# Completion waits at the end of the Activation queue in the two-layer Chebyshev-hop and graph-attention kernel

A Trainium2 kernel in raw Bass, reviewed for correctness before it was run.

## The reference

~~~python
import numpy as np
import jax
import jax.numpy as jnp
def _softmax(x, axis=-1):
    return jax.nn.softmax(x, axis=axis)
def _gelu(x):
    return jax.nn.gelu(x, approximate=True)
def _silu(x):
    return jax.nn.silu(x)
def _sigmoid(x):
    return jax.nn.sigmoid(x)
def _layernorm(x, axis=-1, eps=1e-05):
    m = jnp.mean(x, axis=axis, keepdims=True)
    v = jnp.var(x, axis=axis, keepdims=True)
    return (x - m) / jnp.sqrt(v + eps)
def _scatter_add(tgt, idx, src, axis=0):
    return tgt.at[idx].add(src)
def _segment_sum(src, seg, n):
    return jax.ops.segment_sum(src, seg, n)
kernel_name = 'mk_adj_resnorm_d2_adj_r2_614c04'
def setup_inputs(seed: int=0):
    np.random.seed(seed)
    _w = jnp.asarray
    def _rec_inputs():
        import jax
        import jax.numpy as jnp
        _gk = jax.random.key(seed)
        x = 7.22e-05 + 1 * jax.random.normal(jax.random.fold_in(_gk, 1), (8, 1024, 128), jnp.float32)
        _a = jax.random.bernoulli(jax.random.fold_in(_gk, 2), 0.00195312, (1024, 1024))
        _a = jnp.logical_or(_a, jnp.swapaxes(_a, -1, -2))
        _a = jnp.logical_or(_a, jnp.eye(1024, dtype=bool))
        _af = _a.astype(jnp.float32)
        _af = _af * jax.random.uniform(jax.random.fold_in(_gk, 3), (1024, 1024), jnp.float32, 0.05, 0.000976562)
        adj = _af
        return (x, adj)
    x, adj = _rec_inputs()
    def _L0_gnn_setup():
        import jax, jax.numpy as jnp
        import numpy as np
        B, N, F_IN, F_OUT, ORDERS = (32, 1024, 128, 128, 2)
        NUM_MATRICES = 2 * ORDERS + 1
        def _cheb_hops(x0, A, orders):
            hops = []
            x1 = jnp.einsum('bnf,nw->bwf', x0, A)
            hops.append(x1)
            xk_1, xk_2 = (x1, x0)
            for _ in range(2, orders + 1):
                x2 = 2.0 * jnp.einsum('bnf,nw->bwf', xk_1, A) - xk_2
                hops.append(x2)
                xk_1, xk_2 = (x2, xk_1)
            return hops
        key = jax.random.key(seed)
        k1, k2, k3, k4, k5 = jax.random.split(key, 5)
        X = jax.random.normal(k1, (B, N, F_IN), dtype=jnp.float32)
        A1 = jax.random.uniform(k2, (N, N), dtype=jnp.float32) * (2.0 / N)
        A2 = jax.random.uniform(k3, (N, N), dtype=jnp.float32) * (2.0 / N)
        stdv = 1.0 / np.sqrt(F_OUT)
        Theta1 = jax.random.uniform(k4, (F_IN * NUM_MATRICES, F_OUT), dtype=jnp.float32, minval=-stdv, maxval=stdv)
        bias = jax.random.uniform(k5, (F_OUT,), dtype=jnp.float32, minval=-stdv, maxval=stdv)
        return {'X': X, 'A1': A1, 'A2': A2, 'Theta1': Theta1, 'bias': bias}
    _L0_gnn_all = _L0_gnn_setup()
    _L0_gnn_in = {k: v for k, v in _L0_gnn_all.items() if k in ('Theta1', 'bias')}
    del _L0_gnn_all
    def _L1_gnn_setup():
        import jax, jax.numpy as jnp
        import numpy as np
        _NEG_INF = -1000000000.0
        ALPHA = 0.2
        key = jax.random.key(seed)
        k0, k1, k2, k3, k4 = jax.random.split(key, 5)
        B, N, F_IN, F_OUT = (8, 1024, 128, 128)
        x = jax.random.normal(k0, (B, N, F_IN), dtype=jnp.float32)
        adj = (jax.random.uniform(k1, (N, N)) < 0.02).astype(jnp.float32)
        W = jax.random.normal(k2, (F_IN, F_OUT), dtype=jnp.float32) * (1.0 / np.sqrt(F_IN))
        bound = float(np.sqrt(6.0 / (F_OUT + 1)))
        a_src = jax.random.uniform(k3, (F_OUT, 1), minval=-bound, maxval=bound, dtype=jnp.float32)
        a_dst = jax.random.uniform(k4, (F_OUT, 1), minval=-bound, maxval=bound, dtype=jnp.float32)
        return {'x': x, 'adj': adj, 'W': W, 'a_src': a_src, 'a_dst': a_dst}
    _L1_gnn_all = _L1_gnn_setup()
    _L1_gnn_in = {k: v for k, v in _L1_gnn_all.items() if k in ('W', 'a_src', 'a_dst')}
    del _L1_gnn_all
    return {'x': x, 'adj': adj, 'L0_gnn_Theta1': _L0_gnn_in['Theta1'], 'L0_gnn_bias': _L0_gnn_in['bias'], 'L1_gnn_W': _L1_gnn_in['W'], 'L1_gnn_a_src': _L1_gnn_in['a_src'], 'L1_gnn_a_dst': _L1_gnn_in['a_dst']}
def reference(x, adj, L0_gnn_Theta1, L0_gnn_bias, L1_gnn_W, L1_gnn_a_src, L1_gnn_a_dst):
    import jax
    import jax.numpy as jnp
    def _L0_gnn_ref(X, A1, A2, Theta1, bias):
        import jax, jax.numpy as jnp
        import numpy as np
        B, N, F_IN, F_OUT, ORDERS = (32, 1024, 128, 128, 2)
        NUM_MATRICES = 2 * ORDERS + 1
        def _cheb_hops(x0, A, orders):
            hops = []
            x1 = jnp.einsum('bnf,nw->bwf', x0, A)
            hops.append(x1)
            xk_1, xk_2 = (x1, x0)
            for _ in range(2, orders + 1):
                x2 = 2.0 * jnp.einsum('bnf,nw->bwf', xk_1, A) - xk_2
                hops.append(x2)
                xk_1, xk_2 = (x2, xk_1)
            return hops
        xs = [X] + _cheb_hops(X, A1, ORDERS) + _cheb_hops(X, A2, ORDERS)
        x = jnp.stack(xs, axis=2)
        b, n = (X.shape[0], X.shape[1])
        x = x.reshape(b, n, -1)
        out = jax.nn.relu(x @ Theta1 + bias)
        return out
    def _L1_gnn_ref(x, adj, W, a_src, a_dst):
        import jax, jax.numpy as jnp
        import numpy as np
        _NEG_INF = -1000000000.0
        ALPHA = 0.2
        h = jnp.einsum('bnf,fo->bno', x, W)
        N = h.shape[1]
        e_src = (h @ a_src)[..., 0]
        e_dst = (h @ a_dst)[..., 0]
        e = jax.nn.leaky_relu(e_src[:, :, None] + e_dst[:, None, :], negative_slope=ALPHA)
        adj_loops = jnp.clip(adj + jnp.eye(N, dtype=adj.dtype), 0.0, None)
        e = jnp.where(adj_loops[None, :, :] == 0, _NEG_INF, e)
        attn = jax.nn.softmax(e, axis=-1)
        attn = jnp.nan_to_num(attn, nan=0.0, posinf=0.0, neginf=0.0)
        h_prime = jnp.einsum('bij,bjo->bio', attn, h)
        return jax.nn.elu(h_prime)
    x = _layernorm(x + _L0_gnn_ref(x, adj, adj, L0_gnn_Theta1, L0_gnn_bias), axis=-1)
    x = _layernorm(x + _L1_gnn_ref(x, adj, L1_gnn_W, L1_gnn_a_src, L1_gnn_a_dst), axis=-1)
    return x
_drawn_inputs = setup_inputs
def setup_inputs(seed=0):
    import zlib
    import numpy as np
    out = dict(_drawn_inputs(seed))
    spreads = {}
    factors = {}
    for name, (base, spread) in spreads.items():
        noise = np.random.default_rng([zlib.crc32(name.encode()), seed]).standard_normal(out[name].shape)
        drawn = base * np.exp(spread * noise) if base else spread * noise
        out[name] = jnp.asarray(drawn.astype(out[name].dtype))
    for name, factor in factors.items():
        out[name] = (out[name] * factor).astype(out[name].dtype)
    return out
~~~

## The kernel before

This version failed with a semaphore race:

~~~text
SemaphoreRace: The program ends on core 0 but no engine of the core is ordered after these semaphore increments. Wait for each on core 0 before the program ends (a plain Pool drain also waits for Pool's own DMAs):
  semaphore $128 xt_in0: Activation (I-738) (incremented it to 80)
  semaphore $129 xt_in1: Activation (I-756) (incremented it to 80)
  semaphore $130 xt_in2: Activation (I-774) (incremented it to 80)
  semaphore $131 xt_in3: Activation (I-794) (incremented it to 80)
  semaphore $132 xt_in4: Activation (I-835) (incremented it to 80)
  semaphore $133 xt_in5: Activation (I-855) (incremented it to 80)
  semaphore $134 xt_in6: Activation (I-871) (incremented it to 80)
  semaphore $135 xt_in7: Activation (I-879) (incremented it to 80)
~~~

~~~python
from contextlib import ExitStack
import concourse.bass as bass
from concourse import mybir
F32, F32R, BF16, U8 = mybir.dt.float32, mybir.dt.float32r, mybir.dt.bfloat16, mybir.dt.uint8
ALU = mybir.AluOpType
ACT = mybir.ActivationFunctionType
P = 128
B, N, F = 8, 1024, 128
K = N // P
PAIR = 2
GROUPS = B // PAIR
SLOTS = 2 * K
STEPS = PAIR * K
RING = 8
HB, MB = 2, 3
BANK = 512
HW = F + 3
PVW = F + 1
PV_PER_BANK = BANK // PVW
PV_BANKS = -(-K // PV_PER_BANK)
ALPHA, EPS, MASKED = 0.2, 1e-5, -1e30
XT_TILE, D_TILE, JUNK_TILE = 3, 5, 7
MAXES = {1: (0, (0, 1)), 2: (0, (2, 3)), 3: (0, (4, 5)), 4: (0, (6, 7)), 5: (1, (0, 1, 2)), 6: (1, (3, 4, 5)), 7: (1, (6, 7))}
STEPS_IN = {slot: (2 * (slot - K), 2 * (slot - K) + 1) for slot in range(K, SLOTS)}
PV_IN = {9: (0, 1), 10: (2, 3), 11: (4, 5), 12: (6, 7), 14: (8, 9, 10), 15: (11, 12, 13), SLOTS: (14, 15)}
EPI_SLOT = 13
class Signal:
    def __init__(self, sem, per, first, unit=1):
        self.sem, self.per, self.first, self.unit = sem, per, first, unit
    def level(self, t, i):
        return (t - self.first) * (self.per * self.unit) + (i + 1) * self.unit
def wait(eng, signal, t, i, up=None):
    level = signal.level(t, i)
    if up is not None:
        if not isinstance(level, int):
            register = eng.alloc_register()
            eng.reg_mov(register, level)
            level = register
        eng.wait_ge(up, 1)
    eng.wait_ge(signal.sem, level)
    if up is not None and not isinstance(level, int):
        eng.free_register(level)
def chebyshev_then_attention(nc, x, xt, adj, adjt, theta, bias, w, wt, a_src, a_dst, ident_in, out):
    with ExitStack() as ctx:
        def sb(name, shape, dt=F32):
            return ctx.enter_context(nc.sbuf_tensor(name, shape, dt))
        def sem(name):
            return ctx.enter_context(nc.semaphore(name))
        a_hi = sb("a_hi", [P, K, N], F32R)
        a_lo = sb("a_lo", [P, K, N], F32R)
        neg = sb("neg", [P, K, N], BF16)
        mask_t = sb("mask_t", [P, K, N], U8)
        y_hi = sb("y_hi", [P, K, PAIR * F], F32R)
        y_lo = sb("y_lo", [P, K, PAIR * F], F32R)
        z_hi = sb("z_hi", [P, K, PAIR * F], F32R)
        z_lo = sb("z_lo", [P, K, PAIR * F], F32R)
        xt_sb = sb("xt_sb", [P, K, PAIR, P])
        xn = sb("xn", [P, PAIR, K, F])
        xres = sb("xres", [P, PAIR, K, F])
        haug = sb("haug", [P, PAIR, K, HW])
        rows_ab = sb("rows_ab", [P, PAIR, 2, N])
        ring = sb("ring", [P, RING, N])
        ident = sb("ident", [P, P])
        t24 = sb("t24", [P, F])
        t13 = sb("t13", [P, F])
        t0 = sb("t0", [P, F])
        w_aug = sb("w_aug", [P, F + 2])
        ones = sb("ones", [P, P], F32R)
        bias_r = sb("bias_r", [P, PAIR * F], F32R)
        minus_half = sb("minus_half", [P, 2 * K])
        stats1 = sb("stats1", [P, PAIR, 6])
        mv1 = sb("mv1", [P, K, PAIR, 2])
        rstd1 = sb("rstd1", [P, K, PAIR])
        nmr1 = sb("nmr1", [P, K, PAIR])
        stats2 = sb("stats2", [P, PAIR, K, 6])
        mv2 = sb("mv2", [P, PAIR, K, 2])
        rstd2 = sb("rstd2", [P, PAIR, K])
        nmr2 = sb("nmr2", [P, PAIR, K])
        d_col = sb("d_col", [P, PAIR, K])
        d02 = sb("d02", [P, PAIR, K])
        dmax = sb("dmax", [P, K])
        logit = sb("logit", [P, K])
        m_col = sb("m_col", [P, K])
        ab_col = sb("ab_col", [P, PAIR, 2, K])
        rsum = sb("rsum", [P, PAIR, K])
        hop_ps = ctx.enter_context(nc.psum_tensor("hop_ps", [P, HB, BANK], F32))
        misc_ps = ctx.enter_context(nc.psum_tensor("misc_ps", [P, MB, BANK], F32))
        pv_ps = ctx.enter_context(nc.psum_tensor("pv_ps", [P, PV_BANKS, BANK], F32))
        d_row = nc.dram_tensor("d_row", [PAIR, P, K], F32, kind="Internal").ap()
        ab_row = nc.dram_tensor("ab_row", [PAIR, P, 2, K], F32, kind="Internal").ap()
        consts_in, theta_in = sem("consts_in"), sem("theta_in")
        a_in = [sem(f"a_in{k}") for k in range(K)]
        at_in = [sem(f"at_in{k}") for k in range(K)]
        a_hi_done, a_lo_done, neg_done, mask_done = sem("a_hi_done"), sem("a_lo_done"), sem("neg_done"), sem("mask_done")
        theta_done, wa_mm, w_done, half_done, bias_done, dve_setup = (
            sem("theta_done"), sem("wa_mm"), sem("w_done"), sem("half_done"), sem("bias_done"), sem("dve_setup"))
        xt_in = [Signal(sem(f"xt_in{c}"), 1, 0, 16) for c in range(K)]
        x_in = Signal(sem("x_in"), 1, 0, 16)
        y_mm, y_hi_done, y_lo_done = (Signal(sem(s), K, 0) for s in ("y_mm", "y_hi_done", "y_lo_done"))
        hop_mm = Signal(sem("hop_mm"), SLOTS, 0)
        z_hi_done, z_lo_done = (Signal(sem(s), K, 0) for s in ("z_hi_done", "z_lo_done"))
        x1_done, bn1_done, mv1_done, eps1_done, rstd1_done, nmr1_done, xn_done = (
            Signal(sem(s), K, 0) for s in ("x1_done", "bn1_done", "mv1_done", "eps1_done", "rstd1_done", "nmr1_done", "xn_done"))
        tr_mm, xt_ev, h_mm, h_ev = (Signal(sem(s), K, 1) for s in ("tr_mm", "xt_ev", "h_mm", "h_ev"))
        xres_in = Signal(sem("xres_in"), PAIR, 1, 16)
        d_ready, ab_ready = (Signal(sem(s), PAIR, 1) for s in ("d_ready", "ab_ready"))
        d_out, ab_out = (Signal(sem(s), PAIR, 1, 16) for s in ("d_out", "ab_out"))
        d_in = [Signal(sem(f"d_in{b}"), 1, 1, 16) for b in range(PAIR)]
        ab_in = [Signal(sem(f"ab_in{b}"), 1, 1, 16) for b in range(PAIR)]
        max_done, logit_done, m_done = Signal(sem("max_done"), STEPS, 1), Signal(sem("logit_done"), PAIR, 1), Signal(sem("m_done"), PAIR, 1)
        t2_done, z_done, exp_done, p_done, pv_mm = (
            Signal(sem(s), STEPS, 1) for s in ("t2_done", "z_done", "exp_done", "p_done", "pv_mm"))
        rsum_done, elu_done, w_sum, y_done, bn2_done, mv2_done, eps2_done, rstd2_done, nmr2_done, out_done = (
            Signal(sem(s), PAIR, 1) for s in
            ("rsum_done", "elu_done", "w_sum", "y_done", "bn2_done", "mv2_done", "eps2_done", "rstd2_done", "nmr2_done", "out_done"))
        out_stored = Signal(sem("out_stored"), PAIR, 1, 16)
        def passes(eng, one_pass):
            one_pass(0, True, False)
            with eng.Fori(1, GROUPS) as t:
                one_pass(t, True, True)
            one_pass(GROUPS, False, True)
        def misc_free(eng, t, pos, layer0):
            prev = pos - MB
            if prev >= 2 * K:
                wait(eng, h_ev, t, prev - 2 * K)
            elif prev >= K:
                wait(eng, xt_ev, t, prev - K)
            elif prev >= 0 and layer0:
                wait(eng, y_lo_done, t, prev)
        block = ctx.enter_context(nc.Block())
        @block.sync
        def _(sp):
            for k in range(K):
                sp.dma_start(ring[:, k, :], adj[:, k, :]).then_inc(a_in[k], 16)
            for dst, src in ((ident[:], ident_in), (w_aug[:, 0:F], w)):
                sp.dma_start(dst, src).then_inc(consts_in, 16)
            sp.dma_start(xres[:, 1, 0, :], wt).then_inc(consts_in, 16)
            sp.dma_start(xres[:, 1, 1, 0:1], a_src).then_inc(consts_in, 16)
            sp.dma_start(xres[:, 1, 1, 1:2], a_dst).then_inc(consts_in, 16)
            sp.dma_start(xres[0:1, 1, 2, :], bias).then_inc(consts_in, 16)
            sp.dma_start(xres[1:2, 1, 2, :], bias).then_inc(consts_in, 16)
            sp.dma_start(xn[:], x[0]).then_inc(x_in.sem, 16)
            for k in range(K):
                sp.wait_ge(a_hi_done, k + 1)
                sp.wait_ge(a_lo_done, k + 1)
                sp.wait_ge(neg_done, k + 1)
                sp.dma_start(ring[:, k, :], adjt[:, k, :]).then_inc(at_in[k], 16)
            def one_pass(t, layer0, layer1):
                if not layer1:
                    return
                for b in range(PAIR):
                    wait(sp, d_ready, t, b)
                    sp.dma_start(d_row[b], d_col[:, b, :]).then_inc(d_out.sem, 16)
                    wait(sp, d_out, t, b)
                    sp.dma_start(ring[:, D_TILE + b, :],
                                 d_row[b].rearrange("(o p) k -> o (p k)", o=1).broadcast_to([P, N])).then_inc(d_in[b].sem, 16)
                def rows_to_all(b):
                    wait(sp, ab_ready, t, b)
                    sp.dma_start(ab_row[b], ab_col[:, b]).then_inc(ab_out.sem, 16)
                    wait(sp, ab_out, t, b)
                    sp.dma_start(rows_ab[:, b].rearrange("p a n -> p (a n)"),
                                 ab_row[b].rearrange("(o p) a k -> o (p a k)", o=1).broadcast_to([P, 2 * N])
                                 ).then_inc(ab_in[b].sem, 16)
                rows_to_all(0)
                wait(sp, xn_done, t - 1, K - 1)
                for b in range(PAIR):
                    sp.dma_start(xres[:, b], xn[:, b]).then_inc(xres_in.sem, 16)
                if layer0:
                    wait(sp, xres_in, t, PAIR - 1, theta_done)
                    wait(sp, tr_mm, t, K - 1)
                    sp.dma_start(xn[:], x[t]).then_inc(x_in.sem, 16)
                rows_to_all(1)
                wait(sp, out_stored, t, PAIR - 1, theta_done)
            passes(sp, one_pass)
        @block.gpsimd
        def _(pool):
            nc.gpsimd.memset(minus_half[:], -0.5).then_inc(half_done, 1)
            pool.wait_ge(half_done, 1)
            def rstd1_of(t, c):
                wait(pool, mv1_done, t, c, half_done)
                nc.gpsimd.tensor_scalar(rstd1[:, c, :], mv1[:, c, :, 1], EPS, 1.0, ALU.add, ALU.mult)
                nc.gpsimd.tensor_scalar(nmr1[:, c, :], mv1[:, c, :, 0], -1.0, 0.0, ALU.mult, ALU.add).then_inc(eps1_done.sem, 1)
                wait(pool, eps1_done, t, c)
                nc.gpsimd.tensor_tensor(rstd1[:, c, :], rstd1[:, c, :], minus_half[:, 0:PAIR], ALU.pow).then_inc(rstd1_done.sem, 1)
                wait(pool, rstd1_done, t, c)
                nc.gpsimd.tensor_tensor(nmr1[:, c, :], nmr1[:, c, :], rstd1[:, c, :], ALU.mult).then_inc(nmr1_done.sem, 1)
            def norm2_of(t, b):
                wait(pool, mv2_done, t, b, half_done)
                nc.gpsimd.tensor_scalar(rstd2[:, b], mv2[:, b, :, 1], EPS, 1.0, ALU.add, ALU.mult)
                nc.gpsimd.tensor_scalar(nmr2[:, b], mv2[:, b, :, 0], -1.0, 0.0, ALU.mult, ALU.add).then_inc(eps2_done.sem, 1)
                wait(pool, eps2_done, t, b)
                nc.gpsimd.tensor_tensor(rstd2[:, b], rstd2[:, b], minus_half[:, 0:K], ALU.pow).then_inc(rstd2_done.sem, 1)
                wait(pool, rstd2_done, t, b)
                nc.gpsimd.tensor_tensor(nmr2[:, b], nmr2[:, b], rstd2[:, b], ALU.mult).then_inc(nmr2_done.sem, 1)
                wait(pool, nmr2_done, t, b, half_done)
                for k in range(K):
                    last = nc.gpsimd.tensor_scalar(xres[:, b, k, :], xres[:, b, k, :], rstd2[:, b, k:k + 1], nmr2[:, b, k:k + 1],
                                                   ALU.mult, ALU.add)
                last.then_inc(out_done.sem, 1)
            def store(t, b):
                wait(pool, out_done, t, b, half_done)
                pool.dma_start(out[t - 1][:, b], xres[:, b]).then_inc(out_stored.sem, 16)
            def one_pass(t, layer0, layer1):
                for slot in range(SLOTS):
                    if layer0 and slot >= K:
                        rstd1_of(t, slot - K)
                    if layer1 and slot == EPI_SLOT + 1:
                        norm2_of(t, 0)
                    if layer1 and slot == EPI_SLOT + 2:
                        store(t, 0)
                if layer1:
                    norm2_of(t, 1)
                    store(t, 1)
            passes(pool, one_pass)
        @block.scalar
        def _(act):
            act.dma_start(xres[:, 0, 0:5, :], theta).then_inc(theta_in, 16)
            for c in range(K):
                act.dma_start(xt_sb[:, c], xt[0][:, c]).then_inc(xt_in[c].sem, 16)
            def split_a_hi(k):
                act.wait_ge(a_in[k], 16)
                nc.scalar.copy(a_hi[:, k, :], ring[:, k, :]).then_inc(a_hi_done, 1)
            for k in range(K // 2):
                split_a_hi(k)
            def copy_y_hi(t, c):
                wait(act, y_mm, t, c)
                if not (isinstance(t, int) and t == 0):
                    wait(act, hop_mm, t - 1, K - 1)
                nc.scalar.copy(y_hi[:, c, :], misc_ps[:, c % MB, 0:PAIR * F]).then_inc(y_hi_done.sem, 1)
            def copy_z_hi(t, c):
                wait(act, hop_mm, t, c)
                if not (isinstance(t, int) and t == 0):
                    wait(act, hop_mm, t - 1, SLOTS - 1)
                nc.scalar.copy(z_hi[:, c, :], hop_ps[:, c % HB, 0:PAIR * F]).then_inc(z_hi_done.sem, 1)
            def normalise0(t, c):
                wait(act, nmr1_done, t, c)
                for b in range(PAIR):
                    last = nc.scalar.activation(xn[:, b, c, :], xn[:, b, c, :], ACT.Identity,
                                                bias=nmr1[:, c, b:b + 1], scale=rstd1[:, c, b:b + 1])
                last.then_inc(xn_done.sem, 1)
                act.dma_start(xt_sb[:, c], xt[(t + 1) % GROUPS][:, c]).then_inc(xt_in[c].sem, 16)
            def second_branch(t, s):
                b, k = divmod(s, K)
                if k == 0:
                    wait(act, ab_in[b], t, 0)
                if s == 0:
                    wait(act, max_done, t, STEPS - 1)
                if s >= RING:
                    wait(act, pv_mm, t, s - RING)
                nc.scalar.activation(ring[:, s % RING, :].rearrange("p (k q) -> p k q", k=K),
                                     rows_ab[:, b].rearrange("p a n -> p (a n)").rearrange("p (q a k) -> p a k q", a=2, k=K)[:, 1],
                                     ACT.Identity, bias=d02[:, b, k:k + 1], scale=1.0).then_inc(t2_done.sem, 1)
            def exp(t, s):
                wait(act, z_done, t, s)
                nc.scalar.activation(ring[:, s % RING, :], ring[:, s % RING, :], ACT.Exp).then_inc(exp_done.sem, 1)
            def elu_parts(t, b):
                wait(act, rsum_done, t, b)
                flat = rows_ab[:, b]
                for i in range(K):
                    src = pv_ps[:, i // PV_PER_BANK, (i % PV_PER_BANK) * PVW + 1:(i % PV_PER_BANK + 1) * PVW]
                    nc.scalar.activation(flat[:, 0, i * F:(i + 1) * F], src, ACT.Relu, scale=rsum[:, b, i:i + 1])
                    last = nc.scalar.activation(flat[:, 1, i * F:(i + 1) * F], src, ACT.Exp, scale=rsum[:, b, i:i + 1])
                last.then_inc(elu_done.sem, 1)
            def one_pass(t, layer0, layer1):
                if layer0:
                    for c in range(K):
                        copy_y_hi(t, c)
                        if not layer1 and c >= K // 2:
                            split_a_hi(c)
                    if not layer1:
                        act.wait_ge(wa_mm, 1)
                        nc.scalar.copy(w_aug[:, F:F + 2], pv_ps[:, 0, 0:2]).then_inc(w_done, 1)
                if layer1:
                    for c in range(K):
                        wait(act, tr_mm, t, c)
                        nc.scalar.copy(ring[:, XT_TILE:XT_TILE + PAIR, c * P:(c + 1) * P],
                                       misc_ps[:, (K + c) % MB, 0:PAIR * P].rearrange("p (b q) -> p b q", b=PAIR)
                                       ).then_inc(xt_ev.sem, 1)
                    for i in range(K):
                        b, half = divmod(i, K // 2)
                        wait(act, h_mm, t, i)
                        nc.scalar.copy(haug[:, b, 2 * half:2 * half + 2, 1:HW],
                                       misc_ps[:, (2 * K + i) % MB, :].rearrange("p (e n) -> p e n", e=2)[:, :, 0:F + 2]
                                       ).then_inc(h_ev.sem, 1)
                for slot in range(SLOTS):
                    if layer1:
                        if slot == EPI_SLOT:
                            elu_parts(t, 0)
                        for s in STEPS_IN.get(slot, []):
                            if s == 0:
                                second_branch(t, 0)
                            if s + 1 < STEPS:
                                second_branch(t, s + 1)
                            exp(t, s)
                    if layer0 and slot < K:
                        copy_z_hi(t, slot)
                    if layer0 and slot > K:
                        normalise0(t, slot - K - 1)
                if layer0:
                    normalise0(t, K - 1)
                if layer1:
                    elu_parts(t, 1)
            passes(act, one_pass)
        @block.tensor
        def _(pe):
            pe.wait_ge(consts_in, 16 * 7)
            nc.tensor.matmul(pv_ps[:, 0, 0:2], xres[:, 1, 0, :], xres[:, 1, 1, 0:2], start=True, stop=True).then_inc(wa_mm, 1)
            pe.wait_ge(theta_done, 3)
            def transpose_x(t, c, layer0):
                wait(pe, xn_done, t - 1, c)
                misc_free(pe, t, K + c, layer0)
                for b in range(PAIR):
                    mm = nc.tensor.transpose(misc_ps[:, (K + c) % MB, b * P:(b + 1) * P], xn[:, b, c, :], ident[:])
                mm.then_inc(tr_mm.sem, 1)
            def project_h(t, i):
                b, half = divmod(i, K // 2)
                wait(pe, xt_ev, t, 2 * half + 1)
                misc_free(pe, t, 2 * K + i, True)
                for e in range(2):
                    k = 2 * half + e
                    mm = nc.tensor.matmul(misc_ps[:, (2 * K + i) % MB, e * 256:e * 256 + F + 2],
                                          ring[:, XT_TILE + b, k * P:(k + 1) * P], w_aug[:], start=True, stop=True)
                mm.then_inc(h_mm.sem, 1)
            def project_y(t, c):
                wait(pe, xt_in[c], t, 0)
                misc_free(pe, t, c, True)
                for b in range(PAIR):
                    mm = nc.tensor.matmul(misc_ps[:, c % MB, b * F:(b + 1) * F], xt_sb[:, c, b, :], t24[:],
                                          start=True, stop=True)
                mm.then_inc(y_mm.sem, 1)
            def hop(t, first, together):
                second = first >= K
                hi, lo = (z_hi, z_lo) if second else (y_hi, y_lo)
                th = t0 if second else t13
                prev = first - HB
                if prev >= K:
                    wait(pe, x1_done, t, prev - K)
                elif prev >= 0:
                    wait(pe, z_lo_done, t, prev)
                elif not (isinstance(t, int) and t == 0):
                    wait(pe, x1_done, t - 1, prev + K)
                for k in range(K):
                    if first % K == 0:
                        wait(pe, z_lo_done if second else y_lo_done, t, k)
                    if isinstance(t, int) and first == 0:
                        pe.wait_ge(a_hi_done, k + 1)
                        pe.wait_ge(a_lo_done, k + 1)
                    for slot in range(first, first + together):
                        c = slot % K
                        dst = hop_ps[:, slot % HB, 0:PAIR * F]
                        for n, (sta, mov) in enumerate(((a_hi, hi), (a_hi, lo), (a_lo, hi))):
                            last = k == K - 1 and n == 2
                            if last:
                                for b in range(PAIR):
                                    nc.tensor.matmul(dst[:, b * F:(b + 1) * F], xt_sb[:, c, b, :], th[:],
                                                     start=False, stop=False)
                                if second:
                                    nc.tensor.matmul(dst, ones[:], bias_r[:], start=False, stop=False)
                            mm = nc.tensor.matmul(dst, sta[:, k, c * P:(c + 1) * P], mov[:, k, :],
                                                  start=(k == 0 and n == 0), stop=last)
                        if k == K - 1:
                            mm.then_inc(hop_mm.sem, 1)
            def pv(t, s):
                b, k = divmod(s, K)
                wait(pe, p_done, t, s)
                if s == K:
                    wait(pe, elu_done, t, 0)
                for i in range(K):
                    bank, at = divmod(i, PV_PER_BANK)
                    mm = nc.tensor.matmul(pv_ps[:, bank, at * PVW:(at + 1) * PVW],
                                          ring[:, s % RING, i * P:(i + 1) * P], haug[:, b, k, 0:PVW],
                                          start=(k == 0 and at == 0), stop=(k == K - 1), skip_group_check=True)
                mm.then_inc(pv_mm.sem, 1)
            def one_pass(t, layer0, layer1):
                if layer0:
                    for c in range(K):
                        project_y(t, c)
                if layer1:
                    pe.wait_ge(w_done, 1)
                    for c in range(K):
                        transpose_x(t, c, layer0)
                    for i in range(K):
                        project_h(t, i)
                for slot in range(SLOTS):
                    if layer0 and not layer1 and slot == 0:
                        hop(t, 0, HB)
                    elif layer0 and (layer1 or slot >= HB):
                        hop(t, slot, 1)
                    if layer1:
                        for s in PV_IN.get(slot, []):
                            pv(t, s)
                if layer1:
                    for s in PV_IN[SLOTS]:
                        pv(t, s)
            passes(pe, one_pass)
        @block.vector
        def _(dve):
            v = nc.vector
            chain = [0]
            def link(ins):
                chain[0] += 1
                ins.then_inc(dve_setup, 1)
                dve.wait_ge(dve_setup, chain[0])
            dve.wait_ge(theta_in, 16)
            th = xres[:, 0]
            link(v.tensor_tensor(t24[:], th[:, 2, :], th[:, 4, :], ALU.add))
            v.tensor_tensor(t0[:], th[:, 0, :], t24[:], ALU.subtract).then_inc(theta_done, 1)
            v.tensor_tensor(t13[:], th[:, 1, :], th[:, 3, :], ALU.add).then_inc(theta_done, 1)
            dve.wait_ge(theta_done, 2)
            v.tensor_scalar(t24[:], t24[:], 2.0, None, ALU.mult).then_inc(theta_done, 1)
            dve.wait_ge(consts_in, 16 * 7)
            link(v.memset(haug[:, :, :, 0:1], 1.0))
            link(v.memset(xres[:, 1, 3, :], 1.0))
            link(v.tensor_copy(ones[:], xres[:, 1, 3, :]))
            link(v.memset(xres[:, 1, 4, :], 0.0))
            link(v.tensor_copy(bias_r[:, 0:F], xres[:, 1, 4, :]))
            link(v.tensor_copy(bias_r[:, F:2 * F], xres[:, 1, 4, :]))
            two = slice(0, 2)
            link(v.tensor_copy(bias_r[two, 0:F], xres[two, 1, 2, :]))
            link(v.tensor_tensor(xres[two, 1, 3, :], xres[two, 1, 2, :], bias_r[two, 0:F].bitcast(F32), ALU.subtract))
            link(v.tensor_scalar(xres[two, 1, 4, :], bias_r[two, 0:F].bitcast(F32), ident[two, 0:1], None, ALU.mult))
            for b in range(PAIR):
                link(v.scalar_tensor_tensor(bias_r[two, b * F:(b + 1) * F], xres[two, 1, 3, :], ident[two, 1:2],
                                            xres[two, 1, 4, :], ALU.mult, ALU.add))
            def split_a_lo(k):
                dve.wait_ge(a_hi_done, k + 1)
                v.tensor_tensor(a_lo[:, k, :], ring[:, k, :], a_hi[:, k, :].bitcast(F32), ALU.subtract).then_inc(a_lo_done, 1)
            def neg_of(k):
                dve.wait_ge(a_lo_done, k + 1)
                link(v.tensor_scalar(neg[:, k, :], ring[:, k, :], 0.0, MASKED, ALU.is_le, ALU.mult))
                diag = ring[:, k, k * P:(k + 1) * P]
                link(v.tensor_tensor(diag, diag, ident[:], ALU.add))
                v.tensor_scalar(neg[:, k, k * P:(k + 1) * P], diag, 0.0, MASKED, ALU.is_le, ALU.mult).then_inc(neg_done, 1)
            def mask_of(k):
                dve.wait_ge(at_in[k], 16)
                link(v.tensor_scalar(mask_t[:, k, :], ring[:, k, :], 0.0, None, ALU.is_gt))
                diag = ring[:, k, k * P:(k + 1) * P]
                link(v.tensor_tensor(diag, diag, ident[:], ALU.add))
                v.tensor_scalar(mask_t[:, k, k * P:(k + 1) * P], diag, 0.0, None, ALU.is_gt).then_inc(mask_done, 1)
            def sub_y_lo(t, c):
                wait(dve, y_hi_done, t, c)
                v.tensor_tensor(y_lo[:, c, :], misc_ps[:, c % MB, 0:PAIR * F], y_hi[:, c, :].bitcast(F32),
                                ALU.subtract).then_inc(y_lo_done.sem, 1)
            def sub_z_lo(t, c):
                wait(dve, z_hi_done, t, c)
                v.tensor_tensor(z_lo[:, c, :], hop_ps[:, c % HB, 0:PAIR * F], z_hi[:, c, :].bitcast(F32),
                                ALU.subtract).then_inc(z_lo_done.sem, 1)
            def residual0(t, c):
                if c == 0:
                    wait(dve, x_in, t, 0)
                wait(dve, hop_mm, t, K + c)
                v.scalar_tensor_tensor(xn[:, :, c, :], hop_ps[:, c % HB, 0:PAIR * F].rearrange("p (b f) -> p b f", b=PAIR),
                                       0.0, xn[:, :, c, :], ALU.max, ALU.add).then_inc(x1_done.sem, 1)
                wait(dve, x1_done, t, c)
                for b in range(PAIR):
                    last = v.bn_stats(stats1[:, b, :], xn[:, b, c, :])
                last.then_inc(bn1_done.sem, 1)
                wait(dve, bn1_done, t, c, theta_done)
                for b in range(PAIR):
                    last = v.bn_aggr(mv1[:, c, b, :], stats1[:, b, :])
                last.then_inc(mv1_done.sem, 1)
            def d_columns(t, b):
                wait(dve, h_ev, t, (b + 1) * K // 2 - 1)
                v.tensor_copy(d_col[:, b, :], haug[:, b, :, F + 2])
                v.tensor_scalar(d02[:, b, :], haug[:, b, :, F + 2], ALPHA, None, ALU.mult).then_inc(d_ready.sem, 1)
            def masked_max(t, b, k):
                if k == 0:
                    wait(dve, d_in[b], t, 0, theta_done)
                v.tensor_tensor_reduce(ring[:, JUNK_TILE, :].rearrange("p (k q) -> p k q", k=K),
                                       neg[:, k, :].rearrange("p (k q) -> p k q", k=K),
                                       ring[:, D_TILE + b, :].rearrange("p (q k) -> p k q", k=K),
                                       1.0, 4 * MASKED, ALU.add, ALU.max, dmax[:, k:k + 1]).then_inc(max_done.sem, 1)
                wait(dve, max_done, t, b * K + k, theta_done)
            def ab_columns(t, b):
                s = haug[:, b, :, F + 1]
                v.tensor_tensor(logit[:], s, dmax[:], ALU.add).then_inc(logit_done.sem, 1)
                wait(dve, logit_done, t, b)
                v.scalar_tensor_tensor(m_col[:], logit[:], ALPHA, logit[:], ALU.mult, ALU.max).then_inc(m_done.sem, 1)
                wait(dve, m_done, t, b)
                v.tensor_tensor(ab_col[:, b, 0, :], s, m_col[:], ALU.subtract)
                v.scalar_tensor_tensor(ab_col[:, b, 1, :], s, ALPHA, m_col[:], ALU.mult, ALU.subtract).then_inc(ab_ready.sem, 1)
            def exponent(t, s):
                b, k = divmod(s, K)
                if k == 0:
                    wait(dve, ab_in[b], t, 0)
                wait(dve, t2_done, t, s)
                tile = ring[:, s % RING, :].rearrange("p (k q) -> p k q", k=K)
                v.scalar_tensor_tensor(tile, rows_ab[:, b].rearrange("p a n -> p (a n)").rearrange("p (q a k) -> p a k q", a=2, k=K)[:, 0],
                                       haug[:, b, k, F + 2:F + 3], tile, ALU.add, ALU.max).then_inc(z_done.sem, 1)
            def mask_p(t, s):
                wait(dve, exp_done, t, s)
                v.scalar_tensor_tensor(ring[:, s % RING, :], ring[:, s % RING, :], 1.0, mask_t[:, s % K, :],
                                       ALU.min, ALU.mult).then_inc(p_done.sem, 1)
            def row_sums(t, b):
                wait(dve, pv_mm, t, (b + 1) * K - 1)
                for bank in range(PV_BANKS):
                    lo, hi = bank * PV_PER_BANK, min(K, (bank + 1) * PV_PER_BANK)
                    last = v.reciprocal(rsum[:, b, lo:hi], pv_ps[:, bank, 0:(hi - lo - 1) * PVW + 1:PVW])
                last.then_inc(rsum_done.sem, 1)
            def residual1(t, b):
                wait(dve, elu_done, t, b)
                wait(dve, xres_in, t, PAIR - 1)
                y = xres[:, b].rearrange("p k f -> p (k f)")
                v.scalar_tensor_tensor(y, rows_ab[:, b, 1, :], 1.0, y, ALU.min, ALU.add).then_inc(w_sum.sem, 1)
                wait(dve, w_sum, t, b)
                v.scalar_tensor_tensor(y, rows_ab[:, b, 0, :], -1.0, y, ALU.add, ALU.add).then_inc(y_done.sem, 1)
                wait(dve, y_done, t, b)
                for k in range(K):
                    last = v.bn_stats(stats2[:, b, k, :], xres[:, b, k, :])
                last.then_inc(bn2_done.sem, 1)
                wait(dve, bn2_done, t, b, theta_done)
                for k in range(K):
                    last = v.bn_aggr(mv2[:, b, k, :], stats2[:, b, k, :])
                last.then_inc(mv2_done.sem, 1)
            for k in range(K // 2):
                split_a_lo(k)
            def one_pass(t, layer0, layer1):
                if layer0:
                    for c in range(K):
                        sub_y_lo(t, c)
                        if not layer1 and c >= K // 2:
                            split_a_lo(c)
                if layer1:
                    for b in range(PAIR):
                        d_columns(t, b)
                for slot in range(SLOTS):
                    if layer0 and slot < K:
                        sub_z_lo(t, slot)
                    if layer0 and not layer1:
                        (neg_of if slot < K else mask_of)(slot % K)
                    if layer1:
                        if slot in MAXES:
                            b, blocks = MAXES[slot]
                            for k in blocks:
                                masked_max(t, b, k)
                            if blocks[-1] == K - 1:
                                ab_columns(t, b)
                        if slot == EPI_SLOT:
                            row_sums(t, 0)
                        for s in STEPS_IN.get(slot, []):
                            exponent(t, s)
                            if s:
                                mask_p(t, s - 1)
                        if slot == EPI_SLOT + 1:
                            residual1(t, 0)
                    if layer0 and slot >= K:
                        residual0(t, slot - K)
                if layer1:
                    mask_p(t, STEPS - 1)
                    row_sums(t, 1)
                    residual1(t, 1)
            passes(dve, one_pass)
def kernel(**inputs):
    import numpy as np
    import concourse.bacc as bacc
    from concourse.bass_utils import run_bass_kernel_spmd
    x, adj = np.asarray(inputs["x"]), np.asarray(inputs["adj"])
    theta, w = np.asarray(inputs["L0_gnn_Theta1"]), np.asarray(inputs["L1_gnn_W"])
    blocks = theta.shape[0] // F
    by_block = lambda a: a.reshape(P, K, P, K).transpose(0, 1, 3, 2).reshape(P, K, N)
    laid = {
        "x": x.reshape(GROUPS, PAIR, P, K, F).transpose(0, 2, 1, 3, 4),
        "xt": x.reshape(GROUPS, PAIR, P, K, F).transpose(0, 4, 3, 1, 2),
        "adj": by_block(adj),
        "adjt": by_block(adj.T),
        "theta": theta.reshape(blocks, F, F).transpose(1, 0, 2),
        "bias": np.asarray(inputs["L0_gnn_bias"]).reshape(1, F),
        "w": w,
        "wt": w.T,
        "a_src": np.asarray(inputs["L1_gnn_a_src"]),
        "a_dst": np.asarray(inputs["L1_gnn_a_dst"]),
        "ident_in": np.eye(P, dtype=np.float32),
    }
    laid = {name: np.ascontiguousarray(a) for name, a in laid.items()}
    nc = bacc.Bacc("TRN2", target_bir_lowering=False, num_devices=1)
    aps = {name: nc.dram_tensor(f"in_{name}", a.shape, mybir.dt.from_np(a.dtype), kind="ExternalInput").ap()
           for name, a in laid.items()}
    out = nc.dram_tensor("out_0", [GROUPS, P, PAIR, K, F], F32, kind="ExternalOutput").ap()
    chebyshev_then_attention(nc, out=out, **aps)
    r = run_bass_kernel_spmd(nc, [{f"in_{name}": a for name, a in laid.items()}], core_ids=[0])
    got = np.asarray(r.results[0]["out_0"])
    return got.reshape(GROUPS, P, PAIR, K, F).transpose(0, 2, 1, 3, 4).reshape(B, N, F)
~~~

## The change

The kernel pipelines two graph layers over four pairs of batches. Layer 0 of pair `t` overlaps layer 1 of pair `t - 1`, and `normalise0` prefetches the next pair's transposed input into `xt_sb` on the Activation queue. The last prefetch of each block wraps round to group 0 and nothing consumes it, so its completion was never observed. The change makes the Activation engine wait for each `xt_in[c]` after all passes, so that every DMA has landed before the program ends.

~~~diff
--- before.py
+++ after.py
@@ -300,8 +300,10 @@
                     normalise0(t, K - 1)
                 if layer1:
                     elu_parts(t, 1)
             passes(act, one_pass)
+            for c in range(K):
+                wait(act, xt_in[c], GROUPS, 0)
         @block.tensor
         def _(pe):
             pe.wait_ge(consts_in, 16 * 7)
             nc.tensor.matmul(pv_ps[:, 0, 0:2], xres[:, 1, 0, :], xres[:, 1, 1, 0:2], start=True, stop=True).then_inc(wa_mm, 1)
~~~

## The check

The check is the build for the chip, then a run in the instruction-level simulator with its race detector on. The run must end, and the outputs must be finite and agree with the reference within bounds. The ways it can end:

A. it passes
B. a data race: two accesses to the same memory (SBUF, PSUM or DRAM) that nothing orders, a PSUM bank conflict among them
C. a semaphore race: a wait that different increments can meet, or an increment or clear that is not ordered with a wait and can change what the wait sees
D. deadlock or hang: instructions wait on each other for ever, whether the build finds the cycle, the simulator stops, or the run times out
E. NaN or inf turns up in an output or on the way
F. wrong values: finite, but they differ from the reference by more than the check allows
G. a read of memory that was never written or still holds another tile's data, or an access out of bounds
H. the build refuses the kernel: no space, an operand or instruction that the hardware rules do not allow, or a check of the builder such as low-precision accumulation
I. the chip stops the program with an error

## The review, before the run

**Counts on `xt_in[c]`.** Each semaphore gets one DMA in the Activation prologue. It gets one more in every `normalise0(t, c)`, which runs when `layer0` is true, for t = 0, 1, 2, 3. That makes five DMAs of 16, or 80, the value in the race report.

The new `wait(act, xt_in[c], GROUPS, 0)` computes (4 - 0) * 16 + 16 = 80. `t` is a Python int and `up` is None, so this is a plain `wait_ge(sem, 80)` with no register. It sits after `passes(...)`, outside the `Fori`, and runs once per c. It is reachable and needs every increment.

**Can another set of increments meet a wait?** PE waits for 16, 32, 48 and 64 in `project_y`. DMA number t+2 is issued only after `nmr1_done(t, c)`. That traces back through `mv1_done` and `x1_done` to `hop_mm(t, K + c)`, hence after PE's wait at 16(t+1). Two DMAs on one semaphore are therefore never in flight together. The Trainium skill's page "DMA: Bandwidth & Descriptors" says only the full count shows that all data landed, and every wait here uses a full count.

**Deadlock.** The new waits are the last on the Activation queue and depend only on DMAs already issued from it. No wait written in another engine's section needs a later Activation instruction. The old version already ran to program end.

**Other increments at the end.** The report names only the eight `xt_in` semaphores. `out_stored` reaches 128 and SP waits for (4-1)*32 + 32 = 128. `d_in`, `ab_in`, `xres_in` and `x_in` all have consumers. `mask_done` has no waiter, but it comes from Vector compute in pass 0, followed by much ordered Vector work, and it was not reported.

**`xt_sb` reuse.** The last readers of `xt_sb[:, c]` are the `t0` matmuls of hop slot K + c, ordered before the refill by the chain above. The final refill reads `xt[(3+1) % 4]`, group 0, which is in bounds.

**Values**, which the earlier failure may have hidden:
- Layer 0: `t24` = 2(Θ2+Θ4), `t13` = Θ1+Θ3, `t0` = Θ0-(Θ2+Θ4). Hops compute AᵀY + X·t13, then AᵀZ + X·t0 + bias, which matches the reference recurrence.
- Layout: node = p*K + k throughout. `by_block` puts A[(p,k),(pw,kw)] at column kw*P+pw, so `sta[:, k, c*P:...]` yields Aᵀ block c.
- Bias: rows 0 and 1 of `bias_r` hold the rounded part and remainder, the rest zero; `ones` sums them.
- Attention: `dmax` uses adj rows and `mask_t` uses adjᵀ, each with the identity added. p = exp(max(s+d-m, α(s+d)-m)), capped at 1 and masked. The diagonal is always kept, so a row sum is near 1 or larger and `reciprocal` is safe.
- `pv_ps`: only `at == 0` starts at k = 0. The Trainium skill's PSUM page says a start clears the written bits of the whole bank, so the bank's other 129-column groups overwrite first and then accumulate.
- ELU is relu + min(exp, 1) - 1. Both layernorms use (var+eps)^-0.5, as in the reference.
- Precision: three products (hi·hi, hi·lo, lo·hi) cover the reduced fp32r format. Projections and attention products are plain fp32.

**PSUM.** 2 + 3 + 3 banks make 8, and no bank is added. Misc positions total 24 per full pass, a multiple of 3, so bank rotation stays aligned.

**Uninitialised reads.** `haug` column 0 is set once and never overwritten. Staging in `xres` is written before use and replaced after the setup readers finish.

**Least trusted place.** This is the symbolic `xt[(t + 1) % GROUPS]` inside the `Fori`. It must give 2, 3, 0 for t = 1, 2, 3, and a wrong index that stays in range could show only in values. It built and ran before, and the diff leaves it alone.

A 0.90, B 0.02, C 0.02, D 0.01, E 0.01, F 0.03, G 0.003, H 0.005, I 0.002.

Forecast: A.

## The result

The version passed the check.

## Why

**The defect that was closed.** The earlier run ended with one complaint: nothing was ordered after the increments of `xt_in0` to `xt_in7`, each "incremented it to 80". The diff adds only

`for c in range(K): wait(act, xt_in[c], GROUPS, 0)`

and the check now passes. The two runs decide that these waits were what was missing.

**Why 80 is the right number.** Each semaphore gets 16 from the prologue load and 16 from `normalise0(t, c)` at t = 0, 1, 2 and 3. PE consumes 16, 32, 48 and 64 through `wait(pe, xt_in[c], t, 0)`. The load issued at t = 3 wraps to group 0 through `xt[(t + 1) % GROUPS]`, and no `project_y` follows it. `Signal.level(4, 0)` is 4 * 16 + 16 = 80, which covers exactly that load.

Slips, none of them run:
- `GROUPS - 1` gives 64, which leaves the last increments unobserved, so the same report should return.
- `GROUPS + 1` gives 96, which is never reached, so Activation would wait for ever.
- Waiting only on `xt_in[K - 1]` would leave the other seven without a wait of their own.

**Why the place is right.** The loop follows `passes(act, one_pass)`, so every load has been issued. Placed before `passes`, it would need 80 when only the prologue's 16 can arrive, and Activation would block itself. This was not run. `GROUPS` is a Python integer, so the level needs no register.

**Why only one load is in flight per semaphore.** The refill in `normalise0` comes after `wait(act, nmr1_done, t, c)`. That leads back through `rstd1_done`, `eps1_done`, `mv1_done`, `bn1_done` and `x1_done` to `wait(dve, hop_mm, t, K + c)`. PE issues that hop after its own wait at 16(t + 1), so the previous load had landed before the next was issued. The same chain keeps the refill behind the last matmuls that read `xt_sb[:, c]`. Refilling after `copy_z_hi` instead would let the load overwrite data that the `t0` matmuls still need; not run.

**Other buffers.** The `ring` tiles serve as adjacency staging, transposed input, broadcast rows, scratch and probabilities. In a later pass, the copy into tiles 3 and 4 waits for `tr_mm`, which PE raises after the previous pass's `pv`. The load into tiles 5 and 6 waits for `d_ready`, which follows `h_ev` and `h_mm` and so is also behind that `pv`. Scratch tile 7 is first written after `d_in`.

**What is not settled.** The earlier report says nothing about values. The pass shows agreement within the bounds, but no error figure is printed. `mask_done` has no waiter, yet neither result names it. That Vector's later waits cover it is an inference.

## On a chip

The simulator pass does not show how close the chip's results come to the bounds. The Trainium skill's page "ScalarE: Activation LUTs" reports `exp` errors of up to 165 ULP measured on trn2, and nothing shown measures the hi/lo float32r products on a chip. No chip run is shown.

## The review in hindsight

The deciding step was the count: five loads of 16 per semaphore set against "(4 - 0) * 16 + 16 = 80", together with the chain showing that two loads on one semaphore never overlap. It also established that the new waits come last on their queue and depend only on loads already issued, which closed the deadlock question. The forecast was right.

Two parts were thinner than they read. The review says "Misc positions total 24 per full pass, a multiple of 3, so bank rotation stays aligned". Alignment is not what protects those banks: every pass with layer 0 restarts at bank 0 and the last pass starts at position 8 in bank 2, the first pass uses only 8 positions, and `misc_free` gives no wait for the first three positions of a pass. Protection comes from what PE has already waited for. After the first pass that is `y_lo_done` for every k in the first hop. After later passes it is `p_done`, which lies behind the `h_ev` copies.

The review also never worked through the reuse of `ring`, the buffer with the most roles. The chains exist in the code, so neither gap changed the answer.

## What to carry to other kernels

When a software pipeline prefetches one trip beyond its last consumer, count the increments of each load semaphore against its waits over all trips, and give the surplus load a wait at the end of the program. Check that this wait asks for the exact final count and stands after the last issue. A report that names one unfinished semaphore family says nothing about values, so the rest of the kernel still has to be checked.
